# A change to a kernel

A Trainium2 kernel in raw Bass. Each change is traced through the code before it is run; then its result is given, and at the end why.

## The inputs

From the reference program:

~~~python
kernel_name = 'mk_prb_d1_jaxref_r4_09bffb'
_drawn_inputs = setup_inputs
def setup_inputs(seed: int=0):
    np.random.seed(seed)
    _w = jnp.asarray
    def _L0_attn_setup():
        import jax, jax.numpy as jnp
        import numpy as np
        import math
        N_EMBD = 512
        N_HEADS = 16
        HEAD_DIM = N_EMBD // N_HEADS
        CTX = 512
        def alibi_bias(seq_len: int, n_heads: int) -> jnp.ndarray:
            i = jnp.arange(seq_len)[:, None]
            j = jnp.arange(seq_len)[None, :]
            pos = jnp.where(j <= i, (j - i).astype(jnp.float32), 0.0)
            slopes = 2.0 ** (-8.0 / jnp.arange(1, n_heads + 1, dtype=jnp.float32))
            return slopes[:, None, None] * pos[None, :, :]
        def causal_mask(seq_len: int) -> jnp.ndarray:
            i = jnp.arange(seq_len)[:, None]
            j = jnp.arange(seq_len)[None, :]
            return jnp.where(j > i, -jnp.inf, 0.0).astype(jnp.float32)
        key = jax.random.key(seed)
        k_x, k_qkv, k_o = jax.random.split(key, 3)
        scale = 1.0 / math.sqrt(N_EMBD)
        x = jax.random.normal(k_x, (2, CTX, N_EMBD), dtype=jnp.float32)
        W_qkv = jax.random.normal(k_qkv, (N_EMBD, 3 * N_EMBD), dtype=jnp.float32) * scale
        W_o = jax.random.normal(k_o, (N_EMBD, N_EMBD), dtype=jnp.float32) * scale
        return {'x': x, 'W_qkv': W_qkv, 'W_o': W_o}
    _L0_attn_in = _L0_attn_setup()
    def _L0_ffn_setup():
        import jax, jax.numpy as jnp
        import numpy as np
        B, S, H, E = (4, 512, 512, 8)
        key = jax.random.key(seed)
        k_x, k_wg, k_w, k_b = jax.random.split(key, 4)
        x = jax.random.normal(k_x, (B, S, H), dtype=jnp.float32)
        wg = jax.random.normal(k_wg, (H, E), dtype=jnp.float32) * (1.0 / np.sqrt(H))
        W = jax.random.normal(k_w, (E, H, H), dtype=jnp.float32) * (1.0 / np.sqrt(H))
        b = jax.random.normal(k_b, (E, H), dtype=jnp.float32) * 0.01
        return {'x': x, 'wg': wg, 'W': W, 'b': b}
    _L0_ffn_in = _L0_ffn_setup()
    _d = {'L0_attn_x': _L0_attn_in['x'], 'L0_attn_W_qkv': _L0_attn_in['W_qkv'], 'L0_attn_W_o': _L0_attn_in['W_o'], 'L0_ffn_wg': _L0_ffn_in['wg'], 'L0_ffn_W': _L0_ffn_in['W'], 'L0_ffn_b': _L0_ffn_in['b']}
    _x0 = _d['L0_attn_x']
    _d['L0_attn_x'] = jax.random.normal(jax.random.fold_in(jax.random.key(seed), 1), (2, 2048, 512), dtype=_x0.dtype)
    del _x0
    return _d
def setup_inputs(seed=0):
    import zlib
    import numpy as np
    out = dict(_drawn_inputs(seed))
    spreads = {}
    factors = {'L0_ffn_b': 8.0}
    for name, (base, spread) in spreads.items():
        noise = np.random.default_rng([zlib.crc32(name.encode()), seed]).standard_normal(out[name].shape)
        drawn = base * np.exp(spread * noise) if base else spread * noise
        out[name] = jnp.asarray(drawn.astype(out[name].dtype))
    for name, factor in factors.items():
        out[name] = (out[name] * factor).astype(out[name].dtype)
    return out
~~~

## The kernel

This version passes the check below. Parts that the changes do not touch are left out, as marked.

~~~python
from contextlib import ExitStack
import numpy as np
import concourse.bass as bass
from concourse import mybir
from concourse.alu_op_type import AluOpType as ALU
F32 = mybir.dt.float32
F32R = mybir.dt.float32r
BF16 = mybir.dt.bfloat16
I32 = mybir.dt.int32
ACT = mybir.ActivationFunctionType
AX = mybir.AxisListType
P = 128
B, S, D = 2, 2048, 512
H, DH = 16, 32
E = 8
N = B * S
CH = 512
NCH = N // CH
TPC = CH // P
NT = N // P
KC = D // P
HG = P // DH
G = B * H // HG
GB = H // HG
QT = S // P
QC = S // CH
SLOT_TILES = NT + E - 1
SLOTS = (SLOT_TILES + 1) * P
Y_BUFS = 2
EPS = 1e-5
NEG = -1e30
SCALE = float(np.float32(1.0) / np.sqrt(np.float32(DH)))
SLOPES = [float(np.float32(2.0) ** (np.float32(-8.0) / np.float32(i))) for i in range(1, H + 1)]
ROW_ALIBI = 3 * DH
ROW_MAX = ROW_ALIBI + 2
ROWS = ROW_MAX + 2
ROUNDS = [(c, jb) for c in range(QC) for jb in range(TPC * (c + 1))]
NR = len(ROUNDS)
MAX_UNITS = [(i, kc, hh) for i in range(QT) for kc in range(i // TPC + 1) for hh in range(HG)]
NMU = len(MAX_UNITS)
NSU = NR * HG
S_BANKS, M_BANKS, P_SLOTS = 3, 3, 4
PAIR_OF = {}
# ... lines 44 to 46 left out
NPAIR = len(PAIR_OF) // 2
PAIR_LAST = {p: r for r, p in PAIR_OF.items()}
LAST_ROUND = [max(r for r, (cc, _) in enumerate(ROUNDS) if cc == c) for c in range(QC)]
UNIT, FOLD, TURN, SPLIT = "unit", "fold", "turn", "split"
OF_CHUNK = [[u for u, (i, _, _) in enumerate(MAX_UNITS) if i // TPC == c] for c in range(QC)]
def spread(events, rounds):
    n = len(rounds)
    return {r: events[len(events) * k // n:len(events) * (k + 1) // n] for k, r in enumerate(rounds)}
def units_of(dg, *chunks):
    return [(dg, UNIT, u) for c in chunks for u in OF_CHUNK[c]]
def plan(parts, chains):
    out = [[] for _ in range(NR)]
    for part in parts:
        for r, events in part.items():
            out[r] += events
    for dg, c, r in chains:
        out[r] = [(dg, FOLD, c), *out[r], (dg, TURN, c)]
        out[r + 1] = [(dg, SPLIT, c), *out[r + 1]]
    return out
AHEAD = 9
RATE = NMU // NR
STREAM = units_of(1, *range(QC))
EARLY = STREAM[:RATE * (NR - AHEAD)]
LATE = [(0, UNIT, u) for _, _, u in STREAM[RATE * (NR - AHEAD):]]
PLAN_MID = plan([spread(LATE, range(0, AHEAD)), spread(EARLY, range(AHEAD, NR))],
                [(0, 3, AHEAD), (1, 0, AHEAD + 4), (1, 1, AHEAD + 12), (1, 2, AHEAD + 24)])
PLAN_LAST = plan([spread(LATE, range(0, AHEAD))], [(0, 3, AHEAD)])
PLAN_BEFORE = [units_of(0, 0) + [(0, FOLD, 0)] + units_of(0, 1)[:8] + [(0, TURN, 0), (0, SPLIT, 0)] + units_of(0, 1)[8:]]
PLAN_FIRST = plan([spread(units_of(0, 2), range(0, 9)), spread(units_of(0, 3), range(9, 20)),
                   spread(EARLY, range(20, NR))],
                  [(0, 1, 0), (0, 2, 9), (0, 3, 20), (1, 0, 23), (1, 1, 28), (1, 2, 36)])
def max_banks(this, before, ahead):
    mine = [e for events in this for e in events if e[1] in (UNIT, TURN)]
    theirs = [e for events in before for e in events if e[1] in (UNIT, TURN)]
    out = {}
    for k, e in enumerate(mine):
        bank = (len(mine) - 1 - k) % M_BANKS
        last = None
        if k >= M_BANKS:
            last = mine[k - M_BANKS]
        elif theirs:
            dg, kind, n = theirs[len(theirs) - 1 - bank]
            last = (dg - ahead, kind, n)
        out[e] = bank, last
    return out
BANKS_BEFORE = max_banks(PLAN_BEFORE, [], 0)
BANKS_FIRST = max_banks(PLAN_FIRST, PLAN_BEFORE, 0)
BANKS_MID = max_banks(PLAN_MID, PLAN_MID, 1)
BANKS_LAST = max_banks(PLAN_LAST, PLAN_MID, 1)
def plan_of(g, last):
    if last:
        return PLAN_LAST, BANKS_LAST
    if isinstance(g, int) and g == 0:
        return PLAN_FIRST, BANKS_FIRST
    return PLAN_MID, BANKS_MID
LEAVE_AT = {(LAST_ROUND[c] + 1) % NR: ((LAST_ROUND[c] + 1) // NR, c) for c in range(QC)}
QUARTERS = 4
INVERT_AT = {(LAST_ROUND[c] + 2 + k) % NR: ((LAST_ROUND[c] + 2 + k) // NR, c, k)
             for c in range(QC) for k in range(QUARTERS)}
Y_BEFORE_PAIR = {min([p for p in range(NPAIR) if PAIR_LAST[p] > (LAST_ROUND[c] + 2 + QUARTERS) % NR] or [NPAIR]):
                 ((LAST_ROUND[c] + 2 + QUARTERS) // NR, c) for c in range(QC)}
class Memory:
    pass
def wait_past(eng, sem, count):
    if not isinstance(count, int) or count > 0:
        eng.wait_ge(sem, count)
def earlier_user(u, ring, per_group):
    if u >= ring:
        return 0, u - ring
    return 1, max(v for v in range(per_group) if v % ring == u % ring)
def prenorm_alibi_attention_plus_top1_experts(nc, x, w_qkv, w_o, w_g, w_e, b_e, out):
    m = Memory()
    m.x, m.out = x.rearrange("b s d -> (b s) d"), out.rearrange("b s d -> (b s) d")
    m.w_qkv, m.w_o, m.w_g, m.w_e, m.b_e = w_qkv, w_o, w_g, w_e, b_e
    m.q_hi_d = nc.dram_tensor("q_hi_d", [G, P, S], F32).ap()
    m.q_lo_d = nc.dram_tensor("q_lo_d", [G, P, S], F32).ap()
    m.k_hi_d = nc.dram_tensor("k_hi_d", [G, P, S], F32).ap()
    m.k_lo_d = nc.dram_tensor("k_lo_d", [G, P, S], F32).ap()
    m.v_d = nc.dram_tensor("v_d", [N, D], F32).ap()
    m.xn_d = nc.dram_tensor("xn_d", [N, D], F32).ap()
    m.y_d = nc.dram_tensor("y_d", [G, P, S], F32).ap()
    m.slot_x_d = nc.dram_tensor("slot_x_d", [SLOTS, D], F32).ap()
    m.slot_y_d = nc.dram_tensor("slot_y_d", [SLOT_TILES * P, D], F32).ap()
    m.k_rows_d = nc.dram_tensor("k_rows_d", [4, H, S], F32).ap()
    m.q_rows_d = nc.dram_tensor("q_rows_d", [6, HG, S], F32).ap()
    with ExitStack() as held:
        def sb(name, shape, dt):
            return held.enter_context(nc.sbuf_tensor(name, shape, dt))
        m.ident = sb("ident", [P, P], F32)
        m.ident_bf = sb("ident_bf", [P, P], BF16)
        m.mask_qk = sb("mask_qk", [P, P], BF16)
        m.mask_kq = sb("mask_kq", [P, P], BF16)
        m.ones = sb("ones", [P, DH], F32)
        m.slot = sb("slot", [P, NT], I32)
# ... lines 141 to 145 left out
        with ExitStack() as c:
            with nc.sbuf_tensor("w_nat", [P, 2, E, KC, D], F32) as m.w_nat:
                pass
            m.q_aug = c.enter_context(nc.sbuf_tensor("q_aug", [P, 2, HG, S], F32R))
            m.k_aug = c.enter_context(nc.sbuf_tensor("k_aug", [P, 2, HG, S], F32R))
            attend(nc, m)
            right = lambda n, s, d: held.enter_context(nc.sbuf_tensor(n, s, d, side="right"))
# ... lines 153 to 157 left out
def project_and_route(nc, m):
    NQK = 2 * D // P
    NG = NQK + TPC
    BANKS = 4
    AHEAD = 6
    NV = 12
    EIGHTS = P // H
    KEYS = S // EIGHTS
    ZEROED = 2
    with ExitStack() as c:
        sb = lambda n, s, d: c.enter_context(nc.sbuf_tensor(n, s, d))
        pb = lambda n, s, d: c.enter_context(nc.psum_tensor(n, s, d))
        sem = lambda n: c.enter_context(nc.semaphore(n))
# ... lines 171 to 260 left out
        def chunk_pairs(eng, body):
            body(0, 0, True)
            body(0, 1, True)
            with eng.Fori(1, NCH // 2 - 1) as i:
                body(i, 0, True)
                body(i, 1, True)
            body(NCH // 2 - 1, 0, True)
            body(NCH // 2 - 1, 1, False)
        with nc.Block() as block:
# ... lines 270 to 305 left out
            def _(pool):
# ... lines 307 to 350 left out
                pool.wait_ge(cols_loaded, 32)
                nc.gpsimd.tensor_scalar(key_f[:], key_all[:], passed_col[:, 0:1], None, ALU.subtract).then_inc(tables, 1)
                pool.wait_ge(tables, 7)
                nc.gpsimd.tensor_scalar(sk[:], key_f[:], slope_col[:, 0:1], None, ALU.mult).then_inc(tables, 1)
                pool.wait_ge(tables, 8)
                nc.gpsimd.tensor_copy(sk_hi[:], sk[:]).then_inc(tables, 1)
# ... lines 357 to 367 left out
                for n in range(0, SLOTS // P, ZEROED):
# ... lines 369 to 371 left out
                    pool.dma_start(slots[:, n:n + k, :], zero_f[:, 0:k * D].rearrange("p (n d) -> p n d", d=D)).then_inc(
                        zeros_stored, 16)
                pool.wait_ge(zeros_stored, 16 * len(range(0, SLOTS // P, ZEROED)))
                pool.wait_ge(rows_stored, 16 * 10)
            @block.vector
            def _(dve):
                def norm(ch, i, half):
# ... lines 379 to 386 left out
                    dve.wait_ge(var_done, v + 3)
                    nc.vector.tensor_scalar(mean[:], mean2[:], 0.5, None, ALU.mult).then_inc(var_done, 1)
                    nc.vector.tensor_tensor(diff_sq[:], diff[:], diff[:], ALU.mult).then_inc(var_done, 1)
                    dve.wait_ge(var_done, v + 5)
# ... lines 391 to 410 left out
                def low_parts(ch, half):
                    for k in range(KC):
                        dve.wait_ge(tr_hi_done, ch * KC + k + 1)
                        nc.vector.tensor_tensor(xT_lo[:, half, k], trans_ps[:, k % 2], xT_hi[:, half, k].bitcast(F32),
                                                ALU.subtract).then_inc(tr_lo_done, 1)
                steps = [0]
                def step(ins):
                    steps[0] += 1
                    ins.then_inc(step_done, 1)
                    dve.wait_ge(step_done, steps[0])
                def by_tile(a):
                    return a.unsqueeze(2).to_broadcast([P, NT, E])
                v = nc.vector
                def shift_logits():
                    dve.wait_ge(made, 6)
                    step(v.tensor_copy(rank_f[:], rank_i[:]))
                    step(v.tensor_copy(full_f[:], full_i[:]))
                    dve.wait_ge(logits_ready, 1)
                    step(v.tensor_copy(lg2[:], log_ps[:, :, E:2 * E]))
                    step(v.tensor_tensor(lg[:], log_ps[:, :, 0:E], lg2[:], ALU.add))
                    step(v.tensor_reduce(col[:], lg[:], AX.X, ALU.max))
                    v.tensor_tensor(lg[:], lg[:], by_tile(col[:]), ALU.subtract).then_inc(shifted, 1)
                def gates():
                    dve.wait_ge(exp_done, 1)
                    step(v.tensor_reduce(col[:], ex[:], AX.X, ALU.add))
                    step(v.reciprocal(rcp[:], col[:]))
                    step(v.tensor_tensor(probs[:], ex[:], by_tile(rcp[:]), ALU.mult))
                    step(v.tensor_reduce(m.gate[:], probs[:], AX.X, ALU.max))
                def first_of_largest():
                    step(v.tensor_tensor(cand[:], probs[:], by_tile(m.gate[:]), ALU.is_equal))
                    step(v.tensor_tensor(cand[:], cand[:], rank_f[:].unsqueeze(1).to_broadcast([P, NT, E]), ALU.mult))
                    step(v.tensor_reduce(col[:], cand[:], AX.X, ALU.max))
                    step(v.tensor_tensor(hot[:], cand[:], by_tile(col[:]), ALU.is_equal))
                    v.tensor_copy(hot_bf[:], hot[:]).then_inc(hot_ready, 1)
# ... lines 445 to 477 left out
                def route_before(e):
                    if e == 2:
                        shift_logits()
                    elif e == 4:
                        gates()
                    elif e == 5:
                        first_of_largest()
# ... lines 485 to 513 left out
            def _(act):
                def root_of(ch):
                    act.wait_ge(var_done, ch * NV + 7)
                    nc.scalar.activation(root[:], var_eps[:], ACT.Sqrt).then_inc(root_done, 1)
                def high_parts(ch, half):
                    for k in range(KC):
                        act.wait_ge(transposed, ch * KC + k + 1)
                        nc.scalar.activation(xT_hi[:, half, k], trans_ps[:, k % 2], ACT.Copy).then_inc(tr_hi_done, 1)
                def body(i, half, more):
# ... lines 523 to 528 left out
                    for e in range(NQK):
# ... lines 530 to 536 left out
                        nc.scalar.activation(st_hi[:, e % BANKS], group_ps[:, e % BANKS], ACT.Copy,
                                             scale=SCALE if e < NQK // 2 else 1.0).then_inc(copied, 1)
                    for a in range(TPC):
                        act.wait_ge(group_done, ch * NG + NQK + a + 1)
# ... lines 541 to 549 left out
            def _(pe):
                def transposes(ch, half):
                    pe.wait_ge(xn_done, (ch + 1) * TPC)
                    for k in range(KC):
                        wait_past(pe, tr_lo_done, ch * KC + k - 1)
                        for a in range(TPC):
                            last = nc.tensor.transpose(trans_ps[:, k % 2, a * P:(a + 1) * P],
                                                       xn[:, half, a, k * P:(k + 1) * P], m.ident[:])
                        last.then_inc(transposed, 1)
                def body(i, half, more):
# ... lines 560 to 567 left out
                    for n in range(NG):
# ... lines 569 to 575 left out
                        if n == NQK and not more:
                            pe.wait_ge(hot_ready, 1)
                            nc.tensor.matmul(rank_ps, tri[:], hot_bf[:], start=True, stop=True)
                            nc.tensor.matmul(total_ps, ones_bf[:], hot_bf[:], start=True, stop=True).then_inc(counted, 1)
                        if n == 0:
                            wait_past(pe, copied, ch * NG)
# ... lines 582 to 598 left out
def attend(nc, m):
    with ExitStack() as c:
        sb = lambda n, s, d: c.enter_context(nc.sbuf_tensor(n, s, d))
        pb = lambda n, s, d: c.enter_context(nc.psum_tensor(n, s, d))
        sem = lambda n: c.enter_context(nc.semaphore(n))
# ... lines 604 to 610 left out
        neg_max = sb("neg_max", [P, P], F32)
# ... lines 612 to 615 left out
        score_ps = pb("score_ps", [P, S_BANKS, CH], F32)
        max_ps = pb("max_ps", [P, M_BANKS, CH], F32)
        y_ps = pb("y_ps", [P, CH], F32)
        den_ps = pb("den_ps", [P, CH], F32)
        aug_loaded = [sem("aug_loaded0"), sem("aug_loaded1")]
# ... lines 621 to 624 left out
        max_scored, max_taken = sem("max_scored"), sem("max_taken")
        max_blank, folded, neg_done, max_turned, max_hi_done, max_lo_done = (
            sem("max_blank"), sem("folded"), sem("neg_done"), sem("max_turned"), sem("max_hi_done"), sem("max_lo_done"))
        bias_ready, scored, exp_done, pv_done, pair_added, pair_used = (
            sem("bias_ready"), sem("scored"), sem("probs_ready"), sem("pv_done"), sem("pair_added"), sem("pair_used"))
# ... lines 630 to 632 left out
        AUG = 16 * 8
        MAX_ROWS = 16 * (1 + 2 * HG)
        def groups(eng, step):
            step(0, 0, True, False)
            step(1, 1, False, False)
            with eng.Fori(1, G // 2 - 1) as i:
                step(2 * i, 0, False, False)
                step(2 * i + 1, 1, False, False)
            step(G - 2, 0, False, False)
            step(G - 1, 1, False, True)
        def base(eng, g, per_group):
            if isinstance(g, int):
                return g * per_group
            r = eng.alloc_register(f"base{nc.next_id()}")
            eng.reg_mov(r, g * per_group)
            return eng.snap(r, min_val=2 * per_group, max_val=G * per_group)
        with nc.Block() as block:
            @block.sync
            def _(sp):
                def load_qk(g, half, here, loaded):
                    gb = g % GB
                    for part, (kk, qq) in enumerate(((m.k_hi_d, m.q_hi_d), (m.k_lo_d, m.q_hi_d), (m.k_hi_d, m.q_lo_d))):
                        rows = slice(part * DH, (part + 1) * DH)
                        for aug, d in ((k_aug, kk), (q_aug, qq)):
                            sp.dma_start(aug[rows, half, :, here].bitcast(F32),
                                         d[g].rearrange("(h d) n -> d h n", d=DH)[:, :, here]).then_inc(loaded, 16)
                    sp.dma_start(k_aug[ROW_ALIBI:ROWS, half, :, here].bitcast(F32),
                                 m.k_rows_d.rearrange("r (g h) n -> g r h n", h=HG)[gb][:, :, here]).then_inc(loaded, 16)
                    sp.dma_start(q_aug[ROW_ALIBI:ROWS, half, :, here].bitcast(F32), m.q_rows_d[0:4, :, here]).then_inc(loaded, 16)
                def load(g, half):
                    wait_past(sp, pv_done, (g - 1) * NR)
                    if isinstance(g, int) and g == 1:
                        sp.wait_ge(slots_stored, 16 * NT)
                    if isinstance(g, int) and g == 0:
                        load_qk(g, half, slice(0, S // 2), first_loaded)
                        load_qk(g, half, slice(S // 2, S), aug_loaded[half])
                    else:
                        load_qk(g, half, slice(0, S), aug_loaded[half])
                    gb = g % GB
                    v_bg = m.v_d.rearrange("(b j p) (g e) -> b g p j e", b=B, p=P, e=P)
                    sp.dma_start(v_sb[:, half], v_bg[g // GB, gb]).then_inc(v_loaded[half], 16)
                def max_rows(g, cc, half):
                    n, here = g * QC + cc, slice(cc * CH, (cc + 1) * CH)
                    sp.wait_ge(max_lo_done, n + 1)
                    sp.dma_start(q_aug[ROW_ALIBI:ROW_MAX, half, :, here].bitcast(F32), m.q_rows_d[4:6, :, here]).then_inc(
                        max_rows_loaded[cc % 2], 16)
                    for row, part in ((ROW_MAX, max_hi), (ROW_MAX + 1, max_lo)):
                        for hh in range(HG):
                            sp.dma_start(q_aug[row:row + 1, half, hh, here].bitcast(F32),
                                         part[hh * TPC:(hh + 1) * TPC, cc % 2].bitcast(F32)).then_inc(max_rows_loaded[cc % 2], 16)
                def y_out(g, cc):
                    sp.wait_ge(y_done, g * QC + cc + 1)
                    sp.dma_start(m.y_d[g, :, cc * CH:(cc + 1) * CH], y_sb[:, cc % 2]).then_inc(y_stored[cc % 2], 16)
                def step(g, half, first, last):
                    if first:
                        max_rows(0, 1, 0)
# ... lines 689 to 691 left out
                    else:
                        sp.wait_ge(pv_done, g * NR)
                        for e in range(E):
                            sp.dma_start(m.w_nat[:, 1 - e // (E // 2), e % (E // 2)], m.w_e[e].rearrange("(k p) n -> p k n", p=P)).then_inc(
# ... lines 696 to 726 left out
            def _(pool):
                def bias_of(g, half):
                    wait_past(pool, exp_done, (g - 1) * NSU)
                    nc.gpsimd.tensor_copy(bias[:, half], m.alibi_bias[:, bass.ts(g % GB, HG * QT)]).then_inc(bias_ready, 1)
                bias_of(0, 0)
                xn_t = m.xn_d.rearrange("(n p) d -> p n d", p=P)
                pool.wait_ge(aug_loaded[0], AUG)
                for k, buffer in enumerate((q_aug, k_aug)):
                    rows_sb = buffer[:, 1].bitcast(F32).rearrange("p h (n d) -> p (h n) d", d=D)
                    pool.dma_start(rows_sb, xn_t[:, k * NT // 2:(k + 1) * NT // 2]).then_inc(xn_loaded[k], 16)
                for k, buffer in enumerate((q_aug, k_aug)):
                    rows_sb = buffer[:, 1].bitcast(F32).rearrange("p h (n d) -> p (h n) d", d=D)
                    pool.wait_ge(xn_loaded[k], 16)
                    for n in range(NT // 2):
                        t = k * NT // 2 + n
                        pool.indirect_dma_start(
                            m.slot_x_d, bass.IndirectOffsetOnAxis(ap=m.slot[:, t:t + 1], axis=0),
                            rows_sb[:, n], None).then_inc(slots_stored, 16)
                def normalise(g, cc):
                    n = g * QC + cc
                    pool.wait_ge(inverted, (n + 1) * QUARTERS)
                    nc.gpsimd.tensor_tensor(y_sb[:, cc % 2], y_sb[:, cc % 2], den_sb[:, cc % 2], ALU.mult).then_inc(y_done, 1)
                def step(g, half, first, last):
                    if not last:
                        bias_of(g + 1, 1 - half)
                    exps, used = base(pool, g, NSU), base(pool, g, NPAIR)
                    for p in range(NPAIR + 1):
# ... lines 754 to 763 left out
                        for hh in range(HG):
                            pool.wait_ge(exp_done, exps + (r1 * HG + hh + 1))
                            nc.gpsimd.tensor_tensor(pair_sum[:, p % 2, hh], probs[:, s0, hh], probs[:, s1, hh],
                                                    ALU.add).then_inc(pair_added, 1)
# ... lines 768 to 770 left out
            def _(dve):
                nc.vector.memset(neg_max[:], 0.0).then_inc(max_blank, 1)
                dve.wait_ge(max_blank, 1)
                part = part_max[:].rearrange("p (h i) k -> p h i k", h=HG)
                def take_max(u, bank, units):
                    i, kc, hh = MAX_UNITS[u]
                    w = min(CH, (i + 1) * P - kc * CH)
                    dve.wait_ge(max_scored, units + (u + 1))
                    nc.vector.tensor_reduce(part_max[:, hh * QT + i, kc:kc + 1], max_ps[:, bank, 0:w], AX.X,
                                            ALU.max).then_inc(max_taken, 1)
                def fold(g, cc, units):
                    n = g * QC + cc
                    dve.wait_ge(max_taken, units + (OF_CHUNK[cc][-1] + 1))
                    nc.vector.tensor_reduce(row_max[:].rearrange("p (h i) -> p h i", h=HG),
                                            part[:, :, cc * TPC:(cc + 1) * TPC, 0:cc + 1], AX.X, ALU.max).then_inc(folded, 1)
                    wait_past(dve, max_turned, n)
                    dve.wait_ge(folded, n + 1)
                    nc.vector.tensor_tensor(neg_max[:, 0:HG * TPC], m.max_shift[:, bass.ts(n % (GB * QC), HG * TPC)], row_max[:],
                                            ALU.subtract).then_inc(neg_done, 1)
                def low_rows(g, cc, bank):
                    dve.wait_ge(max_hi_done, g * QC + cc + 1)
                    nc.vector.tensor_tensor(max_lo[:, cc % 2], max_ps[0:HG * TPC, bank, 0:P], max_hi[:, cc % 2].bitcast(F32),
                                            ALU.subtract).then_inc(max_lo_done, 1)
                def maxima(events, banks, g, units):
                    for dg, kind, n in events:
                        if kind == UNIT:
                            take_max(n, banks[dg, kind, n][0], units[dg])
                        elif kind == FOLD:
                            fold(g + dg, n, units[dg])
                        elif kind == SPLIT:
                            low_rows(g + dg, n, banks[dg, TURN, n][0])
                def invert(g, cc, k):
                    dve.wait_ge(accs_left, 2 * (g * QC + cc + 1))
                    quarter = den_sb[:, cc % 2, bass.ts(k, CH // QUARTERS)]
                    nc.vector.reciprocal(quarter, quarter).then_inc(inverted, 1)
                def step(g, half, first, last):
                    events, banks = plan_of(g, last)
                    units = base(dve, g, NMU), None if last else base(dve, g + 1, NMU)
                    for r in range(NR):
                        maxima(events[r], banks, g, units)
                        if r in INVERT_AT:
                            back, cc, k = INVERT_AT[r]
                            if not (first and back):
                                invert(g - back, cc, k)
# ... lines 815 to 819 left out
            def _(act):
                def maxima(events, banks, g):
                    for dg, kind, n in events:
                        if kind == SPLIT:
                            act.wait_ge(max_turned, (g + dg) * QC + n + 1)
                            wait_past(act, max_rows_loaded[n % 2], MAX_ROWS * ((g + dg) * (QC // 2) + n // 2))
                            nc.scalar.activation(max_hi[:, n % 2], max_ps[0:HG * TPC, banks[dg, TURN, n][0], 0:P],
                                                 ACT.Copy).then_inc(max_hi_done, 1)
                def leave(g, cc):
                    act.wait_ge(pv_done, g * NR + LAST_ROUND[cc] + 1)
                    wait_past(act, y_stored[cc % 2], 16 * (g * (QC // 2) + cc // 2))
                    nc.scalar.activation(y_sb[:, cc % 2], y_ps[:], ACT.Copy).then_inc(accs_left, 1)
                    nc.scalar.activation(den_sb[:, cc % 2], den_ps[:], ACT.Copy).then_inc(accs_left, 1)
                def step(g, half, first, last):
                    events, banks = plan_of(g, last)
                    act.wait_ge(bias_ready, g + 1)
                    units, rounds, adds = base(act, g, NSU), base(act, g, NR), base(act, g, NPAIR * HG)
                    for r, (cc, jb) in enumerate(ROUNDS):
                        maxima(events[r], banks, g)
                        off = max(0, jb - TPC * cc) * P
                        back, e = earlier_user(r, P_SLOTS, NR)
                        if not (first and back):
                            act.wait_ge(pv_done, rounds + (e + 1 - back * NR))
                            if e in PAIR_OF:
                                act.wait_ge(pair_added, adds + ((PAIR_OF[e] + 1 - back * NPAIR) * HG))
                        dist = jb - TPC * cc + QT - TPC
                        for hh in range(HG):
                            act.wait_ge(scored, units + (r * HG + hh + 1))
                            nc.scalar.activation(probs[:, r % P_SLOTS, hh, off:CH],
                                                 score_ps[:, (r * HG + hh) % S_BANKS, off:CH], ACT.Exp,
                                                 bias=bias[:, half, hh * QT + dist:hh * QT + dist + 1]).then_inc(exp_done, 1)
                        if r in LEAVE_AT:
                            back, done = LEAVE_AT[r]
                            if not (first and back):
                                leave(g - back, done)
                maxima(PLAN_BEFORE[0], BANKS_BEFORE, 0)
                groups(act, step)
                leave(G - 1, QC - 1)
            @block.tensor
            def _(pe):
                def bank_free(event, g, taken):
                    if event:
                        dg, kind, n = event
                        if kind == UNIT:
                            pe.wait_ge(max_taken, taken[dg] + (n + 1))
                        else:
                            pe.wait_ge(max_lo_done, (g + dg) * QC + n + 1)
                def max_unit(half, u, bank):
                    i, kc, hh = MAX_UNITS[u]
                    w = min(CH, (i + 1) * P - kc * CH)
                    diag = kc == i // TPC
                    last = nc.tensor.matmul(max_ps[:, bank, 0:w], q_aug[0:ROW_MAX, half, hh, i * P:(i + 1) * P],
                                            k_aug[0:ROW_MAX, half, hh, kc * CH:kc * CH + w], start=True, stop=not diag)
                    if diag:
                        last = nc.tensor.matmul(max_ps[:, bank, w - P:w], m.ident_bf[:], m.mask_qk[:], start=False, stop=True)
                    last.then_inc(max_scored, 1)
                def maxima(events, banks, g, half, taken):
                    for dg, kind, n in events:
                        if (dg, kind, n) == (1, UNIT, 0):
                            pe.wait_ge(aug_loaded[1 - half], AUG * ((g + 1) // 2 + 1))
                        bank, earlier = banks[dg, kind, n]
                        bank_free(earlier, g, taken)
                        if kind == UNIT:
                            max_unit((half + dg) % 2, n, bank)
                        else:
                            pe.wait_ge(neg_done, (g + dg) * QC + n + 1)
                            nc.tensor.transpose(max_ps[:, bank, 0:P], neg_max[:], m.ident[:]).then_inc(max_turned, 1)
                def score_unit(half, r, hh, first, exps):
                    cc, jb = ROUNDS[r]
                    off = max(0, jb - TPC * cc) * P
                    diag = jb >= TPC * cc
                    u = r * HG + hh
                    back, e = earlier_user(u, S_BANKS, NSU)
                    if not (first and back):
                        pe.wait_ge(exp_done, exps + (e + 1 - back * NSU))
                    last = nc.tensor.matmul(score_ps[:, u % S_BANKS, off:CH], k_aug[0:ROWS, half, hh, jb * P:(jb + 1) * P],
                                            q_aug[0:ROWS, half, hh, cc * CH + off:(cc + 1) * CH], start=True, stop=not diag)
                    if diag:
                        last = nc.tensor.matmul(score_ps[:, u % S_BANKS, off:off + P], m.ident_bf[:], m.mask_kq[:],
                                                start=False, stop=True)
                    last.then_inc(scored, 1)
                def pair_product(p, start, adds):
                    for hh in range(HG):
                        pe.wait_ge(pair_added, adds + (p * HG + hh + 1))
                        last = nc.tensor.matmul(den_ps[hh * DH:(hh + 1) * DH, :], m.ones[:], pair_sum[:, p % 2, hh],
                                                start=start, stop=False)
                    last.then_inc(pair_used, 1)
                def value_products(g, half, r, exps, adds):
                    cc, jb = ROUNDS[r]
                    off = max(0, jb - TPC * cc) * P
                    final = r == LAST_ROUND[cc]
                    if jb == 0:
                        wait_past(pe, accs_left, 2 * (g * QC + cc))
                    pe.wait_ge(exp_done, exps + (r + 1) * HG)
                    if r - 2 in PAIR_LAST.values():
                        p = PAIR_OF[r - 2]
                        pair_product(p, ROUNDS[r - 2] == (cc, 1), adds)
                    if r not in PAIR_OF:
                        for hh in range(HG):
                            nc.tensor.matmul(den_ps[hh * DH:(hh + 1) * DH, off:CH], m.ones[:],
                                             probs[:, r % P_SLOTS, hh, off:CH], start=jb == 0, stop=final)
                    for hh in range(HG):
                        last = nc.tensor.matmul(y_ps[hh * DH:(hh + 1) * DH, off:CH],
                                                v_sb[:, half, jb, hh * DH:(hh + 1) * DH],
                                                probs[:, r % P_SLOTS, hh, off:CH], start=jb == 0, stop=final)
                    last.then_inc(pv_done, 1)
                def step(g, half, first, last):
                    if first:
                        pe.wait_ge(aug_loaded[0], AUG)
                    pe.wait_ge(v_loaded[half], 16 * (g // 2 + 1))
                    exps, adds = base(pe, g, NSU), base(pe, g, NPAIR * HG)
                    taken = base(pe, g, NMU), None if last else base(pe, g + 1, NMU)
                    plan, banks = plan_of(g, last)
                    for r in range(NR + 1):
                        events = [e for e in plan[r] if e[1] in (UNIT, TURN)] if r < NR else []
                        if r < NR and ROUNDS[r][1] == 0:
                            cc = ROUNDS[r][0]
                            pe.wait_ge(max_rows_loaded[cc % 2], MAX_ROWS * (g * (QC // 2) + cc // 2 + 1))
                        for hh in range(HG):
                            if r < NR:
                                score_unit(half, r, hh, first, exps)
                            maxima(events[len(events) * hh // HG:len(events) * (hh + 1) // HG], banks, g, half, taken)
                        if r:
                            value_products(g, half, r - 1, exps, adds)
                pe.wait_ge(first_loaded, AUG)
                maxima([e for e in PLAN_BEFORE[0] if e[1] in (UNIT, TURN)], BANKS_BEFORE, 0, 0, (0, None))
                groups(pe, step)
def run_experts(nc, m):
    with ExitStack() as c:
        sb = lambda n, s, d: c.enter_context(nc.sbuf_tensor(n, s, d))
        pb = lambda n, s, d: c.enter_context(nc.psum_tensor(n, s, d))
        sem = lambda n: c.enter_context(nc.semaphore(n))
        wT_hi, wT_lo = (t[:].rearrange("p a h n -> p (a h n)").rearrange("p (e k d) -> p e k d", e=E, k=KC)
                        for t in (m.q_aug, m.k_aug))
        w_nat = [m.w_nat[:, 1, e] for e in range(E // 2)] + [m.w_nat[:, 0, e] for e in range(E // 2)]
        w_order = [*range(E // 2, E), *range(E // 2)]
        bias_all = sb("bias_all", [P, E, D], F32)
        rows = sb("rows", [P, 2, D], F32)
        rT_hi = sb("rT_hi", [P, 2, KC, P], F32R)
        rT_lo = sb("rT_lo", [P, 2, KC, P], F32R)
        y_rows = sb("y_rows", [P, 2, D], F32)
        turn_ps = pb("turn_ps", [P, 8, D], F32)
        prod_ps = turn_ps[:, 2:4]
        b_loaded = sem("b_loaded")
        rows_loaded = [sem("rows_loaded0"), sem("rows_loaded1")]
        turned, hi_done, lo_done = sem("w_turned"), sem("w_hi_done2"), sem("w_lo_done2")
        r_turned, r_hi_done, r_lo_done = sem("r_turned"), sem("r_hi_done"), sem("r_lo_done")
# ... lines 967 to 970 left out
        NW = E * KC
        WO_AT = 1
        def is_tile(j, n):
            return isinstance(j, int) and j == n
        def tile_pairs(eng, body):
            body(0, 0, 0, True)
            body(1, 0, 1, True)
            with eng.Fori(1, SLOT_TILES // 2) as i:
                body(2 * i, i, 0, True)
                body(2 * i + 1, i, 1, True)
            body(SLOT_TILES - 1, SLOT_TILES // 2, 0, False)
        with nc.Block() as block:
            x_t = m.slot_x_d.rearrange("(n p) d -> n p d", p=P)
            y_t = m.slot_y_d.rearrange("(n p) d -> n p d", p=P)
            @block.sync
            def _(sp):
                sp.dma_start(bias_all[:], m.b_e.partition_broadcast(P)).then_inc(b_loaded, 16)
                sp.dma_start(rows[:, 0], x_t[0]).then_inc(rows_loaded[0], 16)
                sp.dma_start(rows[:, 1], x_t[1]).then_inc(rows_loaded[1], 16)
                def body(j, i, half, more):
                    if more:
                        sp.wait_ge(r_turned, j + 1)
                        sp.dma_start(rows[:, half], x_t[j + 2]).then_inc(rows_loaded[half], 16)
                tile_pairs(sp, body)
                sp.wait_ge(rows_loaded[1], 16 * (SLOT_TILES // 2 + 1))
# ... lines 996 to 999 left out
                def body(j, i, half, more):
                    pool.wait_ge(y_done, j + 1)
                    pool.dma_start(y_t[j], y_rows[:, half]).then_inc(y_stored[half], 16)
                    if is_tile(j, WO_AT):
                        pool.wait_ge(wo_lo_done, 1)
                        pool.dma_start(m.yT[:, 0], y_chunk(m, 0)).then_inc(y_loaded, 16)
# ... lines 1006 to 1014 left out
                def high_part(j, half):
                    act.wait_ge(r_turned, j + 1)
                    wait_past(act, prod_done, j - 1)
                    nc.scalar.activation(rT_hi[:, half], turn_ps[:, half].rearrange("p (k n) -> p k n", n=P),
                                         ACT.Copy).then_inc(r_hi_done, 1)
                def body(j, i, half, more):
                    if more:
                        high_part(j + 1, 1 - half)
                    if is_tile(j, WO_AT):
                        act.wait_ge(wo_loaded, 16)
                        nc.scalar.activation(m.wo_hi[:], m.yT[:, 0], ACT.Copy).then_inc(wo_hi_done, 1)
# ... lines 1026 to 1036 left out
                def low_part(j, half):
                    dve.wait_ge(r_hi_done, j + 1)
                    nc.vector.tensor_tensor(rT_lo[:, half], turn_ps[:, half].rearrange("p (k n) -> p k n", n=P),
                                            rT_hi[:, half].bitcast(F32), ALU.subtract).then_inc(r_lo_done, 1)
                def body(j, i, half, more):
                    if more:
                        low_part(j + 1, 1 - half)
                    e = dve.value_load(m.tile_expert[0:1, bass.ds(j, 1)], min_val=0, max_val=E - 1)
                    dve.wait_ge(prod_done, j + 1)
                    wait_past(dve, y_stored[half], 16 * i)
                    nc.vector.tensor_tensor(y_rows[:, half], prod_ps[:, half], bias_all[:, e], ALU.add).then_inc(y_done, 1)
                    if is_tile(j, WO_AT):
                        dve.wait_ge(wo_hi_done, 1)
                        nc.vector.tensor_tensor(m.wo_lo[:], m.yT[:, 0], m.wo_hi[:].bitcast(F32),
                                                ALU.subtract).then_inc(wo_lo_done, 1)
# ... lines 1052 to 1065 left out
                def turn_rows(j, i, half):
                    pe.wait_ge(rows_loaded[half], 16 * (i + 1))
                    wait_past(pe, r_lo_done, j - 1)
                    for k in range(KC):
                        last = nc.tensor.transpose(turn_ps[:, half, k * P:(k + 1) * P], rows[:, half, k * P:(k + 1) * P],
                                                   m.ident[:])
                    last.then_inc(r_turned, 1)
                def body(j, i, half, more):
                    if more:
                        turn_rows(j + 1, i + half, 1 - half)
                    e = pe.value_load(m.tile_expert[0:1, bass.ds(j, 1)], min_val=0, max_val=E - 1)
                    pe.wait_ge(r_lo_done, j + 1)
                    wait_past(pe, y_done, j - 1)
                    for k in range(KC):
                        for p, (r_part, w_part) in enumerate(((rT_hi, wT_hi), (rT_lo, wT_hi), (rT_hi, wT_lo))):
                            last = nc.tensor.matmul(prod_ps[:, half], r_part[:, half, k], w_part[:, e, k],
                                                    start=(k == 0 and p == 0), stop=(k == KC - 1 and p == 2))
                    last.then_inc(prod_done, 1)
                turn_rows(0, 0, 0)
                tile_pairs(pe, body)
def y_chunk(m, ch):
    return m.y_d.rearrange("(b g) p (c n) -> b c p g n", b=B, n=CH)[ch // QC, ch % QC]
def combine(nc, m):
    BUFS = 4
    with ExitStack() as c:
        sb = lambda n, s, d: c.enter_context(nc.sbuf_tensor(n, s, d))
        pb = lambda n, s, d: c.enter_context(nc.psum_tensor(n, s, d))
        sem = lambda n: c.enter_context(nc.semaphore(n))
# ... lines 1094 to 1111 left out
                def load_x(ch):
                    wait_past(sp, added, (ch - BUFS + 1) * TPC)
                    sp.dma_start(x_sb[:, ch % BUFS], x_c[ch]).then_inc(x_loaded[ch % BUFS], 16)
                def load_y(ch):
                    sp.wait_ge(yT_lo_done, ch - Y_BUFS + 1)
                    sp.dma_start(m.yT[:, ch % Y_BUFS], y_chunk(m, ch)).then_inc(yT_loaded[ch % Y_BUFS], 16)
# ... lines 1118 to 1130 left out
            def _(pool):
                for ch in range(NCH):
                    wait_past(pool, out_done, (ch - BUFS + 1) * TPC)
                    for a in range(TPC):
                        pool.indirect_dma_start(
                            e_sb[:, ch % BUFS, a], None, m.slot_y_d,
                            bass.IndirectOffsetOnAxis(ap=m.slot[:, bass.ds(ch * TPC + a, 1)], axis=0)).then_inc(
                                e_loaded[ch % BUFS], 16)
            @block.scalar
            def _(act):
                for ch in range(NCH):
                    if ch >= Y_BUFS:
                        act.wait_ge(yT_loaded[ch % Y_BUFS], 16 * (ch // Y_BUFS))
                    wait_past(act, attn_done, (ch - 1) * TPC)
                    nc.scalar.activation(yT_hi[:, ch % 2], m.yT[:, ch % Y_BUFS], ACT.Copy).then_inc(yT_hi_done, 1)
            @block.vector
            def _(dve):
                def low_part(ch):
                    dve.wait_ge(yT_hi_done, ch + 1)
                    nc.vector.tensor_tensor(yT_lo[:, ch % 2], m.yT[:, ch % Y_BUFS], yT_hi[:, ch % 2].bitcast(F32),
                                            ALU.subtract).then_inc(yT_lo_done, 1)
# ... lines 1152 to 1169 left out
            def _(pe):
                for ch in range(NCH):
                    pe.wait_ge(yT_lo_done, ch + 1)
                    for a in range(TPC):
                        n = ch * TPC + a
                        wait_past(pe, added, n + 1 - 2 * TPC)
                        for k in range(KC):
                            for p, (y_part, w_part) in enumerate(((yT_hi, m.wo_hi), (yT_lo, m.wo_hi), (yT_hi, m.wo_lo))):
                                last = nc.tensor.matmul(attn_ps[:, n % (2 * TPC)], y_part[:, ch % 2, k, a * P:(a + 1) * P],
                                                        w_part[:, k], start=(k == 0 and p == 0), stop=(k == KC - 1 and p == 2))
                        last.then_inc(attn_done, 1)
def kernel(**inputs):
# ... lines 1182 to 1186 left out
    for name in names:
        a = np.ascontiguousarray(inputs[name])
        arrays[f"in_{name}"] = a
        args.append(nc.dram_tensor(f"in_{name}", a.shape, mybir.dt.from_np(a.dtype), kind="ExternalInput").ap())
    args.append(nc.dram_tensor("out_rows", (B, S, D), F32, kind="ExternalOutput").ap())
# ... lines 1192 to 1195 left out
~~~

## The check

Each version is built for the chip and then run in the instruction-level simulator with its race detector on. The run must end, and the outputs must be finite and agree with the reference within bounds. A version can fail by a data race, a semaphore race, a deadlock, NaN or inf, wrong values, a read of memory that it has not written, or a refusal by the build. The simulator fills memory that was never written with NaN and refuses most reads of bytes that still belong to an earlier tile.

## Change 1, to the kernel above

~~~diff
--- before.py
+++ after.py
@@ -870,20 +870,29 @@
                     diag = kc == i // TPC
                     last = nc.tensor.matmul(max_ps[:, bank, 0:w], q_aug[0:ROW_MAX, half, hh, i * P:(i + 1) * P],
                                             k_aug[0:ROW_MAX, half, hh, kc * CH:kc * CH + w], start=True, stop=not diag)
-                    if diag:
-                        last = nc.tensor.matmul(max_ps[:, bank, w - P:w], m.ident_bf[:], m.mask_qk[:], start=False, stop=True)
-                    last.then_inc(max_scored, 1)
-                def maxima(events, banks, g, half, taken):
-                    for dg, kind, n in events:
-                        if (dg, kind, n) == (1, UNIT, 0):
-                            pe.wait_ge(aug_loaded[1 - half], AUG * ((g + 1) // 2 + 1))
-                        bank, earlier = banks[dg, kind, n]
-                        bank_free(earlier, g, taken)
-                        if kind == UNIT:
-                            max_unit((half + dg) % 2, n, bank)
-                        else:
-                            pe.wait_ge(neg_done, (g + dg) * QC + n + 1)
-                            nc.tensor.transpose(max_ps[:, bank, 0:P], neg_max[:], m.ident[:]).then_inc(max_turned, 1)
+                    if not diag:
+                        last.then_inc(max_scored, 1)
+                def mask_max_unit(u, bank):
+                    i, kc, hh = MAX_UNITS[u]
+                    w = min(CH, (i + 1) * P - kc * CH)
+                    if kc == i // TPC:
+                        nc.tensor.matmul(max_ps[:, bank, w - P:w], m.ident_bf[:], m.mask_qk[:], start=False,
+                                         stop=True).then_inc(max_scored, 1)
+                def mask_max_units(events, banks):
+                    for event in events:
+                        if event[1] == UNIT:
+                            mask_max_unit(event[2], banks[event][0])
+                def max_event(event, banks, g, half, taken):
+                    dg, kind, n = event
+                    if event == (1, UNIT, 0):
+                        pe.wait_ge(aug_loaded[1 - half], AUG * ((g + 1) // 2 + 1))
+                    bank, earlier = banks[event]
+                    bank_free(earlier, g, taken)
+                    if kind == UNIT:
+                        max_unit((half + dg) % 2, n, bank)
+                    else:
+                        pe.wait_ge(neg_done, (g + dg) * QC + n + 1)
+                        nc.tensor.transpose(max_ps[:, bank, 0:P], neg_max[:], m.ident[:]).then_inc(max_turned, 1)
                 def score_unit(half, r, hh, first, exps):
                     cc, jb = ROUNDS[r]
                     off = max(0, jb - TPC * cc) * P
@@ -894,10 +903,20 @@
                         pe.wait_ge(exp_done, exps + (e + 1 - back * NSU))
                     last = nc.tensor.matmul(score_ps[:, u % S_BANKS, off:CH], k_aug[0:ROWS, half, hh, jb * P:(jb + 1) * P],
                                             q_aug[0:ROWS, half, hh, cc * CH + off:(cc + 1) * CH], start=True, stop=not diag)
-                    if diag:
-                        last = nc.tensor.matmul(score_ps[:, u % S_BANKS, off:off + P], m.ident_bf[:], m.mask_kq[:],
-                                                start=False, stop=True)
-                    last.then_inc(scored, 1)
+                    if not diag:
+                        last.then_inc(scored, 1)
+                def mask_score_unit(r, hh):
+                    cc, jb = ROUNDS[r]
+                    off = (jb - TPC * cc) * P
+                    if off >= 0:
+                        nc.tensor.matmul(score_ps[:, (r * HG + hh) % S_BANKS, off:off + P], m.ident_bf[:], m.mask_kq[:],
+                                         start=False, stop=True).then_inc(scored, 1)
+                def mixed(heads, events, score, event_of):
+                    for k in range(max(len(heads), len(events))):
+                        for hh in heads[k:k + 1]:
+                            score(hh)
+                        for event in events[k:k + 1]:
+                            event_of(event)
                 def pair_product(p, start, adds):
                     for hh in range(HG):
                         pe.wait_ge(pair_added, adds + (p * HG + hh + 1))
@@ -935,14 +954,23 @@
                         if r < NR and ROUNDS[r][1] == 0:
                             cc = ROUNDS[r][0]
                             pe.wait_ge(max_rows_loaded[cc % 2], MAX_ROWS * (g * (QC // 2) + cc // 2 + 1))
-                        for hh in range(HG):
-                            if r < NR:
-                                score_unit(half, r, hh, first, exps)
-                            maxima(events[len(events) * hh // HG:len(events) * (hh + 1) // HG], banks, g, half, taken)
+                        blocks = max(2, -(-len(events) // 2))
+                        for k in range(blocks):
+                            heads = range(HG * k // blocks, HG * (k + 1) // blocks) if r < NR else []
+                            some = events[len(events) * k // blocks:len(events) * (k + 1) // blocks]
+                            mixed(heads, some, lambda hh: score_unit(half, r, hh, first, exps),
+                                  lambda event: max_event(event, banks, g, half, taken))
+                            for hh in heads:
+                                mask_score_unit(r, hh)
+                            mask_max_units(some, banks)
                         if r:
                             value_products(g, half, r - 1, exps, adds)
                 pe.wait_ge(first_loaded, AUG)
-                maxima([e for e in PLAN_BEFORE[0] if e[1] in (UNIT, TURN)], BANKS_BEFORE, 0, 0, (0, None))
+                events = [e for e in PLAN_BEFORE[0] if e[1] in (UNIT, TURN)]
+                for k in range(0, len(events), 2):
+                    for event in events[k:k + 2]:
+                        max_event(event, BANKS_BEFORE, 0, 0, (0, None))
+                    mask_max_units(events[k:k + 2], BANKS_BEFORE)
                 groups(pe, step)
 def run_experts(nc, m):
     with ExitStack() as c:
~~~

### Trace

1. The diff, hunk by hunk.
 - `max_unit`: the diagonal mask matmul leaves this function. `max_scored` is incremented at once only when `not diag`.
 - New `mask_max_unit` and `mask_max_units`: later accumulation of `m.mask_qk` into `max_ps[:, bank, w - P:w]`, with the `max_scored` increment.
 - `max_event`: the old loop body of `maxima`, for one event.
 - `score_unit` and `mask_score_unit`: the same split for `score_ps`, `m.mask_kq` and `scored`.
 - `mixed`: alternates heads and events.
 - `step`: each round is cut into `blocks`, and the masks come at the end of each block.
 - Prologue: the `PLAN_BEFORE` events go in pairs, each pair followed by its masks.

2. Block sizes. `blocks = max(2, -(-len(events) // 2))`. With 0 events there are 2 blocks of 2 heads. With 3 events the blocks take 1 and 2 events; with 4, 2 and 2; with 5, three blocks of 1, 2, 2. At most 2 heads and 2 events sit in one block. The ranges are contiguous and the last ends at 4 and `len(events)`, so nothing is skipped. For `r == NR`, `heads` is `[]`, and slicing it is valid.

3. Can a score wait depend on its own block's mask? Unit u waits for the exp of u - 3 (`S_BANKS` is 3). With two heads per block, u - 3 lies in an earlier block and is already masked. In round 0, heads 0, 1 come first, then 2, 3: unit 3 waits for unit 0, masked one block before. No cycle there.

4. Can the `scored` increments be taken for the wrong unit? `diag = jb >= TPC * cc` depends on the round alone, so all four heads of a round are alike. `mask_score_unit` tests `off >= 0`, the same condition. In a diagonal round both heads' increments come from masks in head order; in other rounds both come from main matmuls in head order. Count u + 1 still means that unit u is complete.

5. Does a max event wait for a mask in its own block? `bank_free` looks three events back, and a block holds at most two events, so the awaited unit is masked already. A TURN waits for `neg_done`, hence for the FOLD over its chunk. In `plan`, FOLD is put in front of the round's events and TURN behind them, so the chunk's units belong to earlier rounds. In `PLAN_BEFORE`, TURN is event 24 while chunk 0 ends at event 15. After TURN, its bank is reused three events later, and `max_lo_done` needs ACT to finish the round holding the TURN, whose scores are masked by then. No cycle.

6. Does delaying a mask harm accumulation? The mask goes to the bank of its own main matmul, with `start=False`. The intervening matmul is in another bank, because consecutive events differ in `(len(mine) - 1 - k) % M_BANKS`. The PSUM page of the Trainium skill says that a first matmul clears bits only in its own 2 KiB bank, so the delayed mask still adds. The written-bits are intact.

7. Can `max_scored` increments be taken for the wrong unit? Unlike the heads, two adjacent max units can differ in `diag`. `MAX_UNITS` runs over `i`, then `kc`, then `hh`, and the diagonal units are those with `kc == i // TPC`.
 - Units 0 to 15: i = 0..3, kc = 0, all diagonal.
 - Units 16 to 19: i = 4, kc = 0, not diagonal; 20 to 23: kc = 1, diagonal.
 - Units 24 to 27: i = 5, kc = 0, not diagonal; 28 to 31: kc = 1, diagonal.
 - Units 32 to 35: i = 6, kc = 0, not diagonal.
 A pair of diagonal then non-diagonal would put the later unit's increment first. The question is whether any block holds such a pair.

8. Pairs in the prologue. Events 0..23 are units 0..23, so pairs start on even units: (22, 23) holds both diagonal units, and no boundary falls inside a pair. Event 24 is TURN, so from there event index = unit + 1. Pairs become (TURN, 24), (25, 26), (27, 28), (29, 30), (31, 32). Pair (27, 28) is non-diagonal then diagonal and keeps its order. Pair (31, 32) is events 32 and 33, diagonal then non-diagonal.

9. That pair by hand. The list has 16 + 32 + 1 = 49 events. Event 32 has bank (48 - 32) % 3 = 1; event 33 has bank 0. Before the pair `max_scored` has received 31 increments, from units 0..30. PE then issues:
 - unit 31 main into bank 1, columns 0:256 (i = 5, kc = 1, w = 256), `stop=False`, no increment;
 - unit 32's `bank_free`, on event 30, which is unit 29: `max_taken` >= 30, reachable;
 - unit 32 main into bank 0, w = 512, `last.then_inc(max_scored, 1)`: count 32;
 - unit 31's mask into bank 1, columns 128:256, increment: count 33.

10. The reader. `take_max(31, ...)` executes `dve.wait_ge(max_scored, units + (u + 1))`, with value 32, then reduces `max_ps[:, 1, 0:256]`. Unit 32's increment meets that wait, while the mask matmul for unit 31 is still behind it on PE. Does anything else order the mask with the read? Between unit 32's main matmul and the mask PE has no wait. DVE's earlier work waits only for smaller counts. The mask's own increment is 33, awaited only by `take_max(32)`. The TensorE page states that matmuls complete in program order, which confirms that count 32 precedes the mask. So a PE write and a DVE read of bank 1, columns 128:256, are unordered, on all partitions.

11. Does the wait stay well defined as a semaphore matter? All `max_scored` increments come from PE in program order, so 32 is always met by the same instruction. It is not an ambiguity between increments; the memory access is what lacks order. The PSUM page also warns that a TensorE write against a VectorE read in one bank and quadrant is a collision.

12. Remaining places. The rounds use the same kind of blocks, so the same pairing may recur there. On the chip, running the reduce without the mask and without overlap would give finite maxima, possibly larger ones. The new matmul operands are the same ones as before, so legality is unchanged.

13. Forecast. The score half holds up, and no deadlock appears. The first fault met is in the prologue, where unit 32's increment releases the reduce of unit 31 before that unit's mask is written. It follows from the fixed instruction order, so a race detector should flag a PE write against a DVE read in `max_ps` bank 1.

Verdict before the run: it fails with a data race (chance of passing: 3 in 100).

### Result

The version failed with a data race.

~~~text
PsumBankConflict: PSUM bank conflict (core 0): DVE READ(max_ps) and the earlier PE WRITE(max_ps) both use PSUM bank 4, partitions 0-31, and nothing orders them: the earlier instruction is PE instruction #1436 and engine DVE is only synchronized with PE instructions through #1435.
Prior Instruction I-11203 :  PE Matmult out=[dt.float32@max_ps_set+640:[[1536, 128], [1, 128]]] in=[dt.bfloat16@mask_qk_set:[[128, 128], [1, 128]], dt.bfloat16@ident_bf_set:[[128, 128], [1, 128]]] start_tensor_calc=False stop_tensor_calc=True tile_size=(128, 128) tile_position=(0, 0)  update:S[max_scored]++1
Current Instruction I-4669 : DVE TensorReduce wait:S[max_scored]>=32 out=[dt.float32@part_max_set+213:[[256, 128], [1, 1]]] in=[dt.float32@max_ps_set+512:[[1536, 128], [1, 256]]] op=AluOpType.max axis=AxisListType.X  update:S[max_taken]++1
~~~

## Trying a fix

Steps 9 and 10 found this fault: the TensorReduce waiting for max_scored>=32 is unit 31's reduce, released by unit 32's increment (PE #1435); PE #1436 is unit 31's mask. Open masks must precede any non-diagonal unit's incrementing matmul, in prologue and rounds alike.

~~~diff
--- before.py
+++ after.py
@@ -865,12 +865,17 @@
                         else:
                             pe.wait_ge(max_lo_done, (g + dg) * QC + n + 1)
+                open_masks = []
                 def max_unit(half, u, bank):
                     i, kc, hh = MAX_UNITS[u]
                     w = min(CH, (i + 1) * P - kc * CH)
                     diag = kc == i // TPC
+                    if not diag:
+                        mask_max_units()
                     last = nc.tensor.matmul(max_ps[:, bank, 0:w], q_aug[0:ROW_MAX, half, hh, i * P:(i + 1) * P],
                                             k_aug[0:ROW_MAX, half, hh, kc * CH:kc * CH + w], start=True, stop=not diag)
                     if not diag:
                         last.then_inc(max_scored, 1)
+                    else:
+                        open_masks.append((u, bank))
                 def mask_max_unit(u, bank):
                     i, kc, hh = MAX_UNITS[u]
@@ -879,8 +884,7 @@
                         nc.tensor.matmul(max_ps[:, bank, w - P:w], m.ident_bf[:], m.mask_qk[:], start=False,
                                          stop=True).then_inc(max_scored, 1)
-                def mask_max_units(events, banks):
-                    for event in events:
-                        if event[1] == UNIT:
-                            mask_max_unit(event[2], banks[event][0])
+                def mask_max_units():
+                    while open_masks:
+                        mask_max_unit(*open_masks.pop(0))
                 def max_event(event, banks, g, half, taken):
                     dg, kind, n = event
@@ -963,5 +967,5 @@
                             for hh in heads:
                                 mask_score_unit(r, hh)
-                            mask_max_units(some, banks)
+                            mask_max_units()
                         if r:
                             value_products(g, half, r - 1, exps, adds)
@@ -971,5 +975,5 @@
                     for event in events[k:k + 2]:
                         max_event(event, BANKS_BEFORE, 0, 0, (0, None))
-                    mask_max_units(events[k:k + 2], BANKS_BEFORE)
+                    mask_max_units()
                 groups(pe, step)
 def run_experts(nc, m):
~~~

Every earlier unit's mask now precedes a non-diagonal unit's increment, so count u + 1 again means that units through u are complete. Masks add no wait, and the list is empty at each block's end, so loop bodies stay consistent. Diagonal pairs still delay their masks. The remaining risk is a fault elsewhere in the mixed score and maximum order that the first stop hid; the bank and wait distances argue against one. Chance of passing: 93 in 100.

The patched version passed the check.

The pass confirms that flushing `open_masks` before a non-diagonal unit's matmul leaves the simulated accesses ordered, with no deadlock; the patched version was not run on a chip. It cures the fault. Given up is only the mask delay past the second unit in a diagonal-then-non-diagonal pair. No run tested the flush in the rounds alone. No further printed place needs mending.

## Why change 1 failed

The rule comes from `take_max(u)`, which waits for count u + 1 and then reads the bank: that count must mean that unit u is complete. Before the change, `max_unit` incremented after both matmuls. The Trainium skill's PSUM page says that a TensorE write and a VectorE read overlapping in one bank and quadrant raise an error and can return wrong data. Even without overlap the reduce may miss the mask; this depends on timing.

The trace in hindsight. Steps 3 and 5 overstate the distance: unit u - 3 and three events back hold only within a group or plan. At a later group's start, `earlier_user` makes score unit 0 wait for the previous group's last unit, 159, and `max_banks` makes the first event of `PLAN_LAST` wait for the last event before it. Those belong to an earlier block, already masked, so the conclusions stand. Step 3's head order for round 0 is also wrong in group 0: there `PLAN_FIRST` gives the round five units and a TURN, hence three blocks with head 0, then head 1, then heads 2 and 3. Unit 0 is masked two blocks before the block of unit 3, so this does not change the conclusion either. Steps 8 to 10 decided the case and hold.

Step 12 left open whether mixed pairs recur inside the rounds. They do: `PLAN_FIRST` spreads chunk 3's 64 units over rounds 9 to 19, and round 11 takes indices 11 to 16 in three pairs. The last pair is unit 111 (i = 12, kc = 3, diagonal) and unit 112 (i = 13, kc = 0, not diagonal). The failing run stopped at the prologue pair and does not show this one; the patched version flushes in both places. Its pass supports steps 3 to 6 in the simulator, since the delayed masks of other pairs and the two-head blocks remain. One part of step 10 rested on left-out lines: DVE's prologue call, which sets `units`, is not printed, and the message's wait confirms the value.

To carry over. When a two-matmul unit's increment is deferred past other units that increment one shared counter at once, list each group's increments in issue order and check that count u + 1 still follows unit u's last write. Do this where the unit kind changes and where an odd event, such as the TURN, or an odd start of a round shifts the pairing.
